# A change to a kernel

A Trainium2 kernel in raw Bass. Each change is traced through the code before it is run; then its result is given, and at the end why.

## The inputs

From the reference program:

~~~python
kernel_name = 'mk_xattn_ffn_d2_seqx_r4_8812b3'
~~~

The reference program's inputs, by name, type and shape:

~~~text
x: float32 [4, 512, 512]
ctx_1024: float32 [4, 512, 256]
L0_xattn_in_proj_w: float32 [512, 256]
L0_xattn_conv_w: float32 [512, 4]
L0_xattn_conv_b: float32 [512]
L0_xattn_x_proj_w: float32 [48, 512]
L0_xattn_dt_proj_w: float32 [512, 16]
L0_xattn_dt_proj_b: float32 [512]
L0_xattn_A_log: float32 [512, 16]
L0_xattn_D: float32 [512]
L0_ffn_router_w: float32 [512, 8]
L0_ffn_gate_w: float32 [8, 512, 512]
L0_ffn_up_w: float32 [8, 512, 512]
L0_ffn_down_w: float32 [8, 512, 512]
L0_ffn_shared_gate_w: float32 [512, 512]
L0_ffn_shared_up_w: float32 [512, 512]
L0_ffn_shared_down_w: float32 [512, 512]
L1_xattn_in_proj_w: float32 [512, 256]
L1_xattn_conv_w: float32 [512, 1, 4]
L1_xattn_conv_b: float32 [512]
L1_xattn_x_proj_w: float32 [48, 512]
L1_xattn_dt_proj_w: float32 [512, 16]
L1_xattn_dt_proj_b: float32 [512]
L1_xattn_A_log: float32 [512, 16]
L1_xattn_D: float32 [512]
L1_ffn_gate_w: float32 [8, 512]
L1_ffn_shared_gate_w: float32 [1, 512]
L1_ffn_shared_gate_up_w: float32 [2816, 512]
L1_ffn_shared_down_w: float32 [512, 1408]
L1_ffn_w13: float32 [8, 704, 512]
L1_ffn_w2: float32 [8, 512, 352]
~~~

## The kernel

This version passes the check below. Parts that the changes do not touch are left out, as marked.

~~~python
from contextlib import ExitStack
import concourse.bass as bass
from concourse import mybir
F32 = mybir.dt.float32
I32 = mybir.dt.int32
U32 = mybir.dt.uint32
ALU = mybir.AluOpType
ACT = mybir.ActivationFunctionType
AX = mybir.AxisListType.X
P = 128
B, L, D = 4, 512, 512
T = B * L // P
NJ = D // P
# ... lines 14 to 16 left out
DK = D // P
# ... lines 18 to 20 left out
class Moe:
    def __init__(self, k):
# ... lines 23 to 26 left out
        self.tiles = self.choices * T + E - 1
        self.tiles += self.tiles % 2
# ... lines 29 to 47 left out
    def __init__(self, eng, sem, per=0, turn=0, base=0):
        self.eng, self.sem, self.n, self.turn, self.per, self.base = eng, sem, 0, turn, per, base
    def __call__(self, ins):
        self.n += 1
        ins.then_inc(self.sem, 1)
        self.eng.wait_ge(self.sem, self.turn * self.per + self.base + self.n)
    def close(self):
        assert self.n == self.per, (self.n, self.per)
def program(nc, x, ctxT, mix, moe0, moe1, out):
    ctx = ExitStack()
    with ctx:
        def sb(name, shape, dt=F32):
            return ctx.enter_context(nc.sbuf_tensor(name, shape, dt))
        held = []
        def sem(name):
            held.append(nc.alloc_semaphore(name=name))
            return held[-1]
        def clear_semaphores():
            nc.all_engine_barrier()
            nc.clear_and_free_semaphores(held)
            nc.all_engine_barrier()
            held.clear()
        def dram(name, shape, dt=F32):
            return nc.dram_tensor(name, shape, dt, kind="Internal").ap()
        X = sb("X", [P, T, D])
        Y = sb("Y", [P, T, L])
        big = sb("big", [P, DK * 2 * FS + NCHUNK * D])
        Bb = big[:, 0:NS * L].rearrange("p (n l) -> p n l", n=NS)
        Cb = big[:, NS * L:2 * NS * L].rearrange("p (n l) -> p n l", n=NS)
        cx = big[:, 0:B * DC * L].rearrange("p (b c l) -> p b c l", b=B, c=DC)
        sgu = big[:, 0:DK * 2 * FS].rearrange("p (c f) -> p c f", c=DK)
        sdw = big[:, DK * 2 * FS:DK * 2 * FS + NCHUNK * D].rearrange("p (c n) -> p c n", c=NCHUNK)
        W = sb("W", [P, 12 * 512])
        winT = W[:, 0:DC * D].rearrange("p (c e) -> p c e", c=DC)
        xprT = W[:, 1024:1024 + NJ * 48].rearrange("p (j r) -> p j r", j=NJ)
        xpad = [W[:, 1280 + 516 * i:1280 + 516 * i + L + 3] for i in range(2)]
        cv = [W[:, 2560 + 512 * i:2560 + 512 * (i + 1)] for i in range(2)]
        cth = [W[:, 3584 + 512 * i:3584 + 512 * (i + 1)] for i in range(2)]
        zb = [W[:, 512 * i:512 * (i + 1)] for i in range(2)]
        zth = [W[:, 1024 + 512 * i:1024 + 512 * (i + 1)] for i in range(2)]
        vb = [W[:, 2048 + 512 * i:2048 + 512 * (i + 1)] for i in range(4)]
        dtwT = sb("dtwT", [P, D])
        xds = sb("xds", [P, B, L])
        cw = sb("cw", [P, NJ, NTAP])
        cbias = sb("cbias", [P, NJ])
        dtb = sb("dtb", [P, NJ])
        dsk = sb("dsk", [P, NJ])
        An = sb("An", [P, NJ, NS])
        work = sb("work", [P, 20 * 512])
        def wk(i):
            return work[:, 512 * i:512 * (i + 1)]
        delta = [wk(0), wk(1)]
        du = [wk(2), wk(3)]
        dBu = [wk(4), wk(5)]
        hC = [wk(6 + i) for i in range(3)]
        expo, logp, poly = wk(9), wk(10), wk(11)
        mv = sb("mv", [P, T, 2])
        bst = sb("bst", [P, NJ, 6])
        mvr = sb("mvr", [P, NJ, 2])
        mvz = sb("mvz", [P, NJ, 2])
        small = sb("small", [P, 3 * NJ])
        ve, ve2, rzh = [small[:, NJ * i:NJ * (i + 1)] for i in range(3)]
        powers = sb("powers", [P, 3])
        rstd = sb("rstd", [P, T, 1])
        rstdx = sb("rstdx", [P, T, 1])
        ident = sb("ident", [P, P])
        zero = wk(19)
        slot = sb("slot", [P, 2, T], I32)
        wgt = sb("wgt", [P, 3, T])
        eid = sb("eid", [1, 40], I32)
        bank = [ctx.enter_context(nc.psum_tensor(f"bank{i}", [P, 512], F32)) for i in range(8)]
        bc_d = dram("bc_d", [2 * B, 32, L])
        sh_d = dram("sh_d", [T, P, D])
        moes = [Moe(0), Moe(1)]
        xs_d = [dram(f"xs_d{k}", [moes[k].tiles * P, D]) for k in range(2)]
        ys_d = [dram(f"ys_d{k}", [moes[k].tiles * P, D]) for k in range(2)]
        pbias = sb("pbias", [P, 2])
        x_in = nc.alloc_semaphore(name="x_in")
        consts = nc.alloc_semaphore(name="consts_set")
        def stage_setup():
            s_z = sem("const_set")
            with nc.Block() as block:
# ... lines 130 to 136 stand in the diff
                    nc.gpsimd.memset(powers[:, 1:2], -0.5)
                    nc.gpsimd.memset(powers[:, 2:3], 0.5)
                    pool.wait_ge(s_z, 1)
                    nc.gpsimd.affine_select(out=ident[:, :], in_=ident[:, :], compare_op=ALU.not_equal, fill=1.0,
                                            base=0, pattern=[[-1, P]], channel_multiplier=1).then_inc(consts, 1)
        def stage_proj(k, first=None):
            first_pool, first_pe, first_act, first_dve = first or [lambda eng: None] * 4
            m = mix[k]
            n = f"p{k}_"
            w_in, ctx_in = sem(n + "weights_in"), sem(n + "ctx_in")
            xp_done, xpad_done, conv_done = sem(n + "xp_done"), sem(n + "xpad_done"), sem(n + "conv_done")
            th_done, u_done, xd_done, xds_done = sem(n + "th_done"), sem(n + "u_done"), sem(n + "xd_done"), sem(n + "xds_done")
            bc_out, chain, expa, pad0 = sem(n + "bc_out"), sem(n + "chain"), sem(n + "exp_a"), sem(n + "pad0")
            stat_done, mean_done, rstd_done = sem(n + "stat"), sem(n + "mean"), sem(n + "rstd")
            zeroed, tap_done = sem(n + "zeroed"), sem(n + "first_tap_done")
            XP, XD = bank[0:4], bank[4]
            with nc.Block() as block:
                @block.sync
                def _(sp):
                    sp.dma_start(winT, m["in_proj"].rearrange("(c p) e -> p c e", p=P)).then_inc(w_in, 16)
                    sp.dma_start(cx, ctxT.rearrange("b (c p) l -> p b c l", p=P)).then_inc(ctx_in, 16)
                    sp.dma_start(xprT, m["x_proj"].rearrange("(j p) r -> p j r", p=P)).then_inc(w_in, 16)
                    sp.wait_ge(pad0, 4)
                    sp.dma_start(dtwT[0:NR, :], m["dt_proj"]).then_inc(w_in, 16)
                    sp.dma_start(cw[:, :, :], m["conv_w"].rearrange("(j p) w -> p j w", p=P)).then_inc(w_in, 16)
                    sp.dma_start(An[:, :, :], m["A_log"].rearrange("(j p) n -> p j n", p=P)).then_inc(w_in, 16)
                    for t_sb, t_d in ((cbias, "conv_b"), (dtb, "dt_b"), (dsk, "D")):
# ... lines 164 to 180 stand in the diff
                    pe.wait_ge(w_in, 128)
                    pe.wait_ge(ctx_in, 16)
                    def in_proj(b, j):
                        if not (isinstance(b, int) and b == 0):
                            pe.wait_ge(xpad_done, b * NJ + (j - 3))
                        for c in range(DC):
                            last = nc.tensor.matmul(XP[j][:, :], winT[:, c, j * P:(j + 1) * P], cx[:, b, c, :],
                                                    start=c == 0, stop=c == DC - 1)
                        last.then_inc(xp_done, 1)
                    def x_proj(b, j):
                        if j == 0:
                            at_least(pe, xds_done, b)
                        pe.wait_ge(u_done, b * NJ + j + 1)
                        nc.tensor.matmul(XD[0:48, :], xprT[:, j, :], Y[:, b * NJ + j, :], start=j == 0,
                                         stop=j == NJ - 1).then_inc(xd_done, 1)
                    for j in range(NJ):
                        in_proj(0, j)
                    def batch(b):
                        for j in range(NJ):
                            if not (isinstance(b, int) and b == B - 1):
                                in_proj(b + 1, j)
                            x_proj(b, j)
                    in_batches(pe, batch)
                @block.gpsimd
# ... lines 205 to 210 stand in the diff
                @block.scalar
                def _(act):
                    first_act(act)
                    act.wait_ge(w_in, 128)
                    nc.scalar.activation(An[:, :, :], An[:, :, :], ACT.Exp).then_inc(expa, 1)
                    act.wait_ge(pad0, 4)
                    act.wait_ge(chain, 2)
                    def copy_xd(b):
                        act.wait_ge(xd_done, (b + 1) * NJ)
                        nc.scalar.copy(xds[0:48, b, :], XD[0:48, :]).then_inc(xds_done, 1)
                    def tanh(b, j):
                        act.wait_ge(conv_done, b * NJ + j + 1)
                        nc.scalar.activation(cth[j % 2], cv[j % 2], ACT.Tanh).then_inc(th_done, 1)
                    def batch(b):
                        for j in range(NJ):
                            act.wait_ge(xp_done, b * NJ + j + 1)
                            at_least(act, conv_done, b * NJ + j - 1)
                            nc.scalar.copy(xpad[j % 2][:, 3:3 + L], XP[j][:, :]).then_inc(xpad_done, 1)
                            act.wait_ge(xpad_done, b * NJ + j + 1)
                            at_least(act, u_done, b * NJ + j - 1)
                            nc.scalar.activation(cv[j % 2], xpad[j % 2][:, 0:L], ACT.Identity, bias=cbias[:, j:j + 1],
                                                 scale=cw[:, j, 0:1]).then_inc(tap_done, 1)
                            if j:
                                tanh(b, j - 1)
                            if j == 1 and not (isinstance(b, int) and b == 0):
                                copy_xd(b - 1)
                        tanh(b, NJ - 1)
                    in_batches(act, batch)
                    copy_xd(B - 1)
                @block.vector
                def _(dve):
                    first_dve(dve)
                    for i in range(2):
                        nc.vector.memset(xpad[i][:, 0:3], 0.0).then_inc(pad0, 1)
                    dve.wait_ge(w_in, 128)
                    link = Chain(dve, chain)
                    link(nc.vector.tensor_scalar_mul(cw[:, :, :], cw[:, :, :], 0.5))
                    link(nc.vector.tensor_scalar_mul(cbias[:, :], cbias[:, :], 0.5))
                    dve.wait_ge(expa, 1)
                    link(nc.vector.tensor_scalar_mul(An[:, :, :], An[:, :, :], -1.0))
                    base = link.n
                    def batch(b):
                        link = Chain(dve, chain, per=2 * NJ, turn=b, base=base)
                        def u_of(j):
                            dve.wait_ge(th_done, b * NJ + j + 1)
                            nc.vector.scalar_tensor_tensor(Y[:, b * NJ + j, :], cth[j % 2], 1.0, cv[j % 2],
                                                           ALU.add, ALU.mult).then_inc(u_done, 1)
                        for j in range(NJ):
                            dve.wait_ge(tap_done, b * NJ + j + 1)
                            for w in range(1, NTAP):
                                ins = nc.vector.scalar_tensor_tensor(cv[j % 2], xpad[j % 2][:, w:w + L], cw[:, j, w:w + 1],
                                                                     cv[j % 2], ALU.mult, ALU.add)
                                if w < NTAP - 1:
                                    link(ins)
                                if w == 1 and j:
                                    u_of(j - 1)
                            ins.then_inc(conv_done, 1)
                        u_of(NJ - 1)
                        link.close()
                    in_batches(dve, batch)
                    if k == 0:
                        dve.wait_ge(x_in, 16)
                        dve_stats(dve, stat_done, mean_done)
        def scan_stage(k, side, pair):
            n = f"s{k}_"
            B_in, C_in = [sem(n + f"B_in{c}") for c in range(4)], [sem(n + f"C_in{c}") for c in range(4)]
            dt_done, pre_read, t_done, sp_l = sem(n + "dt_done"), sem(n + "dt_read"), sem(n + "exp_done"), sem(n + "log_done")
            poly_done, delta_done, du_done = sem(n + "poly_done"), sem(n + "delta_done"), sem(n + "du_done")
            dA_done, dBu_done, scan_done, hC_done = sem(n + "dA_done"), sem(n + "dBu_done"), sem(n + "scan_done"), sem(n + "hC_done")
            sum_done, y_done, picked = sem(n + "sum_done"), sem(n + "y_done"), sem(n + "picked")
            added, pool_added = sem(n + "pair_added"), sem(n + "pair_added_by_pool")
            H, YS = bank[0:4], bank[4]
            per = 2 if pair else 1
            sums = NS // per
            y_at = 2 if pair else 1
            side.y_done = y_done
            ring = [2 * (v % 2) for v in range(sums)] if pair else [i % 3 for i in range(NS - 1)] + [1]
            hC = [wk(6 + i) for i in range(3)] + ([wk(19)] if pair else [])
            def pooled(v):
                return pair and v % 2 == 0
# ... lines 291 to 501 left out
        def pool_rstd(pool, mean_done, rstd_done):
            pool.wait_ge(mean_done, T)
            nc.gpsimd.tensor_tensor(rstd[:, :, 0], mv[:, :, 1], powers[:, 0:1].broadcast_to([P, T]), ALU.add).then_inc(rstd_done, 1)
            pool.wait_ge(rstd_done, 1)
            nc.gpsimd.tensor_tensor(rstd[:, :, 0], rstd[:, :, 0], powers[:, 1:2].broadcast_to([P, T]), ALU.pow).then_inc(rstd_done, 1)
            pool.wait_ge(rstd_done, 2)
            nc.gpsimd.tensor_tensor(rstdx[:, :, 0], rstd[:, :, 0], powers[:, 2:3].broadcast_to([P, T]), ALU.mult).then_inc(rstd_done, 1)
# ... lines 509 to 516 left out
        def wset(k, q):
            F = moes[k].F
# ... lines 519 to 522 left out
            dn = R[:, DK * 2 * F:DK * 2 * F + 3 * D].rearrange("p (c n) -> p c n", c=3)
# ... lines 524 to 600 left out
        def stage_shared1(w):
# ... lines 602 to 637 left out
            with nc.Block() as block:
# ... lines 639 to 652 left out
                def _(pool):
# ... lines 654 to 661 left out
                    for b in range(B):
# ... lines 663 to 666 left out
                        nc.gpsimd.tensor_tensor(ve, mvz[:, :, 1], powers[:, 0:1].broadcast_to([P, NJ]), ALU.add).then_inc(C["root_done"], 1)
                        pool.wait_ge(C["root_done"], 3 * b + 1)
                        nc.gpsimd.tensor_tensor(ve, ve, powers[:, 1:2].broadcast_to([P, NJ]), ALU.pow).then_inc(C["root_done"], 1)
                        pool.wait_ge(C["root_done"], 3 * b + 2)
                        nc.gpsimd.tensor_tensor(rzh, ve, powers[:, 2:3].broadcast_to([P, NJ]), ALU.mult).then_inc(C["root_done"], 1)
                        pool.wait_ge(C["mean2_done"], t0 + NJ)
                        nc.gpsimd.tensor_tensor(ve2, mvr[:, :, 1], powers[:, 0:1].broadcast_to([P, NJ]), ALU.add).then_inc(C["rstd_done"], 1)
                        nc.gpsimd.tensor_copy(mv[:, t0:t0 + NJ, 0], mvr[:, :, 0]).then_inc(C["rstd_done"], 1)
                        pool.wait_ge(C["rstd_done"], 3 * b + 2)
                        nc.gpsimd.tensor_tensor(rstd[:, t0:t0 + NJ, 0], ve2, powers[:, 1:2].broadcast_to([P, NJ]), ALU.pow).then_inc(C["rstd_done"], 1)
                    pool.wait_ge(C["v_done"], T)
                    route_pool(pool)
                    for t in range(T):
                        pool.wait_ge(F["sc_done"], t + 1)
                        for c in range(2):
                            nc.gpsimd.indirect_dma_start(
                                out=xs_d[1][:, :], out_offset=bass.IndirectOffsetOnAxis(ap=slot[:, c, t:t + 1].bitcast(U32), axis=0),
# ... lines 684 to 922 left out
        def route_parts(k, room, before_bank, total_bank):
            M = moes[k]
            NT, NC = M.tiles, M.choices
# ... lines 926 to 944 left out
            def bt(v):
                return v.unsqueeze(2).broadcast_to([P, T, E])
            def be(v, m):
                return v.unsqueeze(1).broadcast_to([P, m, E])
# ... lines 949 to 1045 left out
        def scatter_parts():
# ... lines 1047 to 1049 left out
            def gpsimd(pool):
                route_pool(pool)
                for t in range(T):
                    pool.wait_ge(row_done, t + 1)
                    nc.gpsimd.indirect_dma_start(
                        out=xs_d[0][:, :], out_offset=bass.IndirectOffsetOnAxis(ap=slot[:, 0, t:t + 1].bitcast(U32), axis=0),
# ... lines 1056 to 1067 left out
        def stage_experts(k, w):
            M = moes[k]
            N, F, chunks, NB = M.tiles, M.F, M.chunks, M.sets
# ... lines 1071 to 1082 left out
            xs_v = xs_d[k].rearrange("(t p) d -> t p d", p=P)
# ... lines 1084 to 1189 left out
                run = {"sp": self.sync, "pe": self.tensor, "act": self.scalar, "dve": self.vector, "pool": self.gpsimd}[name]
# ... lines 1191 to 1388 left out
        class Experts(Nothing):
            PIECES = 14
            def __init__(self, k, w):
                self.k, self.w, self.N = k, w, moes[k].tiles
# ... lines 1393 to 1397 left out
                self.xs = xs_d[k].rearrange("(t p) d -> t p d", p=P)
# ... lines 1399 to 1407 left out
                    {"sp": self.sync, "pe": self.tensor, "act": self.scalar, "dve": self.vector,
                     "pool": self.nothing}[name](eng, b * self.per + f, f % 2, p % self.PIECES)
# ... lines 1410 to 1424 left out
                        {"sp": self.sync, "pe": self.tensor, "act": self.scalar, "dve": self.vector,
                         "pool": self.nothing}[name](eng, t, t % 2, m)
# ... lines 1427 to 1520 left out
        def stage_combine(k):
            NC = moes[k].choices
# ... lines 1523 to 1578 left out
def kernel(**inputs):
# ... lines 1580 to 1593 left out
    for k in range(2):
# ... lines 1595 to 1597 left out
        mixers.append({
# ... lines 1599 to 1605 left out
            "D": give(f"D{k}", column(a[p + "D"])),
# ... lines 1607 to 1626 left out
~~~

## The check

Each version is built for the chip and then run in the instruction-level simulator with its race detector on. The run must end, and the outputs must be finite and agree with the reference within bounds. A version can fail by a data race, a semaphore race, a deadlock, NaN or inf, wrong values, a read of memory that it has not written, or a refusal by the build. The simulator fills memory that was never written with NaN and refuses most reads of bytes that still belong to an earlier tile.

## Change 1, to the kernel above

~~~diff
--- before.py
+++ after.py
@@ -130,7 +130,6 @@
                 @block.gpsimd
                 def _(pool):
                     nc.gpsimd.memset(ident[:, :], 0.0).then_inc(s_z, 1)
-                    nc.gpsimd.memset(zero, 0.0)
                     nc.gpsimd.memset(pbias[:, 0:1], -0.75 * 3.0 ** -0.5)
                     nc.gpsimd.memset(pbias[:, 1:2], 2.0 ** -7)
                     nc.gpsimd.memset(powers[:, 0:1], 1e-5)
@@ -164,17 +163,15 @@
                         sp.dma_start(t_sb[:, :], m[t_d]).then_inc(w_in, 16)
                     if k == 0:
                         sp.dma_start(X[:, :, :], x.rearrange("(t p) d -> p t d", p=P)).then_inc(x_in, 16)
-                        sp.wait_ge(consts, 1)
-                        for i in range(2):
-                            sp.dma_start(xs_d[i].rearrange("(t p) d -> p t d", p=P),
-                                         zero.unsqueeze(1).broadcast_to([P, moes[i].tiles, D])).then_inc(zeroed, 16)
+                    sp.wait_ge(pad0, 5)
+                    sp.dma_start(xs_d[k].rearrange("(t p) d -> p t d", p=P),
+                                 zero.unsqueeze(1).broadcast_to([P, moes[k].tiles, D])).then_inc(zeroed, 16)
                     def batch(b):
                         sp.wait_ge(xds_done, b + 1)
                         sp.dma_start(bc_d[b + k * B], xds[NR:NR + 2 * NS, b, :]).then_inc(bc_out, 16)
                     in_batches(sp, batch)
                     sp.wait_ge(bc_out, 16 * B)
-                    if k == 0:
-                        sp.wait_ge(zeroed, 32)
+                    sp.wait_ge(zeroed, 16)
                 @block.tensor
                 def _(pe):
                     first_pe(pe)
@@ -205,6 +202,7 @@
                 def _(pool):
                     nc.gpsimd.memset(dtwT[:, :], 0.0).then_inc(pad0, 1)
                     nc.gpsimd.memset(xds[:, :, :], 0.0).then_inc(pad0, 1)
+                    nc.gpsimd.memset(zero, 0.0).then_inc(pad0, 1)
                     first_pool(pool)
                     if k == 0:
                         pool_rstd(pool, mean_done, rstd_done)
~~~

### Trace

**Step 1. Hunks.**
1. Setup, gpsimd: `nc.gpsimd.memset(zero, 0.0)` goes. Buffer `zero` = `wk(19)`, the last 512 columns of `work`.
2. `stage_proj`, sync: the `k == 0` path loses `sp.wait_ge(consts, 1)` and the loop that zeroed `xs_d[0]` and `xs_d[1]`. Each `k` now runs `sp.wait_ge(pad0, 5)` and one DMA from `zero` to `xs_d[k]`. The closing wait becomes `sp.wait_ge(zeroed, 16)`.
3. `stage_proj`, gpsimd: `nc.gpsimd.memset(zero, 0.0).then_inc(pad0, 1)` joins as a third memset.

**Step 2. Does anything read `zero` before its new write?** The printed reader is the DMA behind `sp.wait_ge(pad0, 5)`. The incrementers of `pad0` are two Vector memsets (`xpad[0]`, `xpad[1]`) and three Pool memsets (`dtwT`, `xds`, `zero`). Their total is 5, so a wait for 5 needs all of them, `zero` included. NaN cannot reach `xs_d` by this route. `wk(19)` is also `hC[3]` when `pair` is set, and the refill in each `stage_proj(k)` restores the zeros for k = 1. Whether the omitted `first` work touches `wk(19)` is not visible.

**Step 3. Count of `zeroed`.** The semaphore is made per call by `sem(n + "zeroed")`. One DMA adds 16 and the wait asks for 16. The Trainium skill's DMA page says only the full 16 means that all data landed, which this wait meets. `xs_d[0]` is filled before `scatter_parts`, and `xs_d[1]` before the shared stage's scatter, if the stages run in that sequence; the call order is left out.

**Step 4. The dropped `consts` wait.** In the sync queue it guarded the read of `zero`. That order is now carried by `pad0`. The increment on `affine_select` stays, so other waits on `consts` can still be met.

**Step 5. New neighbours in the sync queue.** The sequence is: `pad0 >= 4`, loads of `dtwT`, `cw`, `An` and three small tensors (for k = 0 also of `X`), then `pad0 >= 5`, then the zeroing DMA. The `w_in` DMAs number 8 (`winT`, `xprT`, `dtwT`, `cw`, `An`, three small), which gives 128, and all are issued before the new wait. Vector's memsets stand before its `dve.wait_ge(w_in, 128)`, and Pool's three stand before `first_pool(pool)`. Vector's `first_dve` comes earlier, as it did before the change. No printed cycle arises.

**Step 6. What does `pad0 >= 4` mean now?** Two waits keep the old number: `sp.wait_ge(pad0, 4)` before the `dtwT` load, and `act.wait_ge(pad0, 4)`. Previously exactly 4 increments existed, so the value 4 named all of them. Now there are 5, for k = 0 from two queues that nothing orders against each other.

Schedule A: Vector finishes both memsets and Pool finishes `dtwT` and `xds`; the value is 4 and `zero` is still pending.
Schedule B: Pool finishes `dtwT`, `xds` and `zero` while Vector has finished only `xpad[0]`; the value is 4 and `xpad[1]` is still pending.

For k = 0 both are open when the sync wait is met: it is the first wait on `pad0`, and neither queue waits on the other in between. So different increments can meet this one wait.

**Step 7. Does another line close the ambiguity?** For the scalar wait, `act.wait_ge(w_in, 128)` comes first, but `w_in` reaches 128 through sync after its `pad0 >= 4`, not after 5. `expa` is the scalar engine's own. `act.wait_ge(chain, 2)` follows the `pad0` wait, so it cannot fix which increments met it. For the sync wait, nothing at all precedes it on that semaphore.

**Step 8. Does the ambiguity also corrupt data?** For `dtwT`, both schedules include Pool's first memset, so the load does not collide with it. For `xpad[1]`, the scalar read of `xpad[j % 2][:, 0:L]` also sits behind `chain >= 2`, whose increments come from Vector instructions after both memsets. The Trainium skill's Vector page says the next op does not start until the pipe empties, and that it is a strict FIFO engine, so the pads are likely written by then. `xds` is copied into after `chain` and `xd_done`, and its memset is within the first four in both schedules. The values probably survive; the semaphore ordering does not.

**Step 9. Weighing.** Space and operands are unchanged in kind: a Pool memset of SBUF and a broadcast-source DMA of the same form. The only fault found is the `pad0 >= 4` pair of waits, which four of five unordered increments can satisfy in more than one way. It does not depend on values and is present on the first `stage_proj(0)`. The forecast is that the race detector should report a semaphore race on `pad0` at the sync wait for 4.

Verdict before the run: it fails with a semaphore race (chance of passing: 6 in 100).

### Result

The version failed with a semaphore race.

~~~text
SemaphoreRace: SP (I-81) waits for semaphore $115 p0_pad0 >= 4, which can be met by Pool (I-246) (incremented it to 1), Pool (I-247) (incremented it to 2), DVE (I-388) (incremented it to 3), Pool (I-248) (incremented it to 4) and also by Pool (I-246) (incremented it to 1), Pool (I-247) (incremented it to 2), DVE (I-388) (incremented it to 3), DVE (I-389) (incremented it to 5): on hardware the wait may pass after either.
~~~

## Trying a fix

Step 6 found it. The message's first list has `pad0` at 4 through Pool's I-248; its second omits I-248 and takes Vector's I-389 at 5. Five increments meet a wait for 4. Both such waits, sync's and the scalar engine's, must name all five.

~~~diff
--- before.py
+++ after.py
@@ -156,5 +156,5 @@
                     sp.dma_start(cx, ctxT.rearrange("b (c p) l -> p b c l", p=P)).then_inc(ctx_in, 16)
                     sp.dma_start(xprT, m["x_proj"].rearrange("(j p) r -> p j r", p=P)).then_inc(w_in, 16)
-                    sp.wait_ge(pad0, 4)
+                    sp.wait_ge(pad0, 5)
                     sp.dma_start(dtwT[0:NR, :], m["dt_proj"]).then_inc(w_in, 16)
                     sp.dma_start(cw[:, :, :], m["conv_w"].rearrange("(j p) w -> p j w", p=P)).then_inc(w_in, 16)
@@ -212,5 +212,5 @@
                     act.wait_ge(w_in, 128)
                     nc.scalar.activation(An[:, :, :], An[:, :, :], ACT.Exp).then_inc(expa, 1)
-                    act.wait_ge(pad0, 4)
+                    act.wait_ge(pad0, 5)
                     act.wait_ge(chain, 2)
                     def copy_xd(b):
~~~

Two Vector and three Pool memsets give exactly 5, so each wait now has one set that meets it. All five precede the queues' waits on `w_in`, so no printed cycle arises. The remaining risk is unprinted: for k = 1 the refill of `wk(19)` may meet the `first` work that runs beside it, or a later reader may have relied on the dropped `consts` wait. A pass is more likely than not. Chance of passing: 77 in 100.

The patched version passed the check.

The run confirms that no wait on `pad0` is refused now; on a chip the version was not run. Both waits name all five memsets, which cures the ambiguity, but the `dtwT` load now also waits for the `zero` memset. The fix's "must name all five" is too strict: a semaphore of its own for the `zero` memset would leave `pad0` with the four increments that both old waits count, and the `dtwT` load would not wait for `zero`. With the sync hunk in place the scalar hunk adds no order either, since `act.wait_ge(w_in, 128)` already needs the `dtwT` load, which is issued after all five memsets. No run tested either hunk alone. The forecast's "All five precede the queues' waits on `w_in`" is false for Pool, which shows no such wait. Its remarks on `first` work and later readers were guesses at left-out lines.

## Why change 1 failed

The rule is in the message's text: a wait that different sets of increments can meet is refused. Before the change `pad0` had no increment beyond the four counted.

On a chip, harm is unlikely (not run). Both sets contain the `dtwT` and `xds` memsets, and the `dtwT` load needs only the first. The DMA reading `zero` waited for all five. The scalar read of `xpad[1]` also stands behind `chain >= 2`, two later Vector instructions, the second issued after a wait on the first.

The trace in hindsight. Step 6 decided it.

Step 8 is false where "The Trainium skill's Vector page says ... that it is a strict FIFO engine": the TensorE and PSUM pages say that, and the Vector page warns that the drain is "not a data-visibility fence". The better support is the semaphore on the later Vector multiplies.

Step 9's "four of five unordered increments" is false: three sit in Pool's queue and two in Vector's; only the queues are unordered with each other, leaving two sets.

Steps 2 and 3 left `first` work and stage order open, since those lines are omitted. The patched version passed with the refill and the zeroing DMAs in place, so neither led to a failure in the check. By step 7 the scalar wait for 4 shared the ambiguity, but the message names only SP.

To carry over. When an increment is added to a semaphore that two engines raise, recheck every older wait on it: a threshold that used to equal the total can become ambiguous once it falls below the new total, unless each increment that the wait does not count is ordered after the wait or after the increments that it counts.
